# A change to a kernel

A Trainium2 kernel in raw Bass. Each change is traced through the code before it is run; then its result is given, and at the end why.

## The inputs

From the reference program:

~~~python
kernel_name = 'mk_hybrid_d2_jaxref_r8_68a1e7'
~~~

The reference program's inputs, by name, type and shape:

~~~text
L0_attn_a_x: float32 [2, 512, 256]
L0_attn_a_Wq: float32 [256, 2048]
L0_attn_a_Wk: float32 [256, 2048]
L0_attn_a_Wv: float32 [256, 2048]
L0_attn_a_Wo: float32 [2048, 256]
L0_attn_a_betas: float32 [1, 16, 1, 128]
L0_attn_b_Wq: float32 [256, 2048]
L0_attn_b_bq: float32 [2048]
L0_attn_b_Wk: float32 [256, 2048]
L0_attn_b_bk: float32 [2048]
L0_attn_b_Wv: float32 [256, 2048]
L0_attn_b_bv: float32 [2048]
L0_attn_b_Wo: float32 [2048, 256]
L0_attn_b_bo: float32 [256]
L0_ffn_gate_w: float32 [8, 256]
L0_ffn_shared_gate_w: float32 [1, 256]
L0_ffn_shared_gate_up_w: float32 [1408, 256]
L0_ffn_shared_down_w: float32 [256, 704]
L0_ffn_w13: float32 [8, 352, 256]
L0_ffn_w2: float32 [8, 256, 176]
L1_attn_a_Wq: float32 [256, 256]
L1_attn_a_bq: float32 [256]
L1_attn_a_Wk: float32 [64, 256]
L1_attn_a_bk: float32 [64]
L1_attn_a_Wv: float32 [64, 256]
L1_attn_a_bv: float32 [64]
L1_attn_a_Wo: float32 [256, 256]
L1_attn_a_bo: float32 [256]
L1_attn_b_Wq: float32 [256, 256]
L1_attn_b_Wk: float32 [256, 64]
L1_attn_b_Wv: float32 [256, 64]
L1_attn_b_Wout: float32 [256, 256]
L1_ffn_gate_w: float32 [8, 256]
L1_ffn_w1: float32 [8, 256, 352]
L1_ffn_w2: float32 [8, 176, 256]
L1_ffn_sw1: float32 [176, 256]
L1_ffn_sw2: float32 [176, 256]
L1_ffn_sw3: float32 [256, 176]
~~~

## The kernel

This version passes the check below. Parts that the changes do not touch are left out, as marked.

~~~python
import itertools
from contextlib import ExitStack
import concourse.bass as bass
from concourse import mybir
ALU = mybir.AluOpType
ACT = mybir.ActivationFunctionType
AX = mybir.AxisListType
F32 = mybir.dt.float32
F32R = mybir.dt.float32r
BF16 = mybir.dt.bfloat16
U32 = mybir.dt.uint32
P = 128
B, S, D = 2, 512, 256
TOK = B * S
NT = TOK // P
TB = S // P
DC = D // P
HALF = 512
NHALF = TOK // HALF
LN_EPS = 1e-5
NEG = -1e30
N_EXP, TOP_K, INTER = 8, 2, 176
# ... lines 23 to 26 left out
FFN_COLS = W_DOWN + D
def f32(ap):
    return ap.bitcast(F32)
# ... lines 30 to 33 left out
        self.engine, self.sem, self.n = engine, sem, 0
# ... lines 35 to 38 left out
def product(pe, out, stationary, moving, first, last):
    (sh, sl), (mh, ml) = stationary, moving
    pe.matmul(out, sh, mh, start=first, stop=False, skip_group_check=True)
    pe.matmul(out, sh, ml, start=False, stop=False, skip_group_check=True)
    return pe.matmul(out, sl, mh, start=False, stop=last, skip_group_check=True)
# ... lines 44 to 55 left out
    def __init__(self, nc, ctx, sem, name, res, banks, xn=None):
        sb = lambda what, shape: ctx.enter_context(nc.sbuf_tensor(f"{name}_{what}", shape, F32))
        self.res, self.banks = res, banks
# ... lines 59 to 63 left out
        self.normed, self.turned = sem("ln_normed"), sem("ln_turned")
# ... lines 65 to 110 left out
def ffn_stage(nc, name, res, weights, gate_w, owner_is_gated, renormalise):
    n_chunks = weights.shape[0]
    with ExitStack() as ctx:
        sem = ctx.enter_context(Semaphores(nc, name))
        sb = lambda what, shape, dt=F32: ctx.enter_context(nc.sbuf_tensor(f"{name}_{what}", shape, dt))
        banks = [ctx.enter_context(nc.psum_tensor(f"{name}_bank{i}", [P, HALF], F32)) for i in range(8)]
        acc = banks[:4]
        gate_bank = (banks[4], banks[6])
        up_bank = (banks[5], banks[7])
        norm = Norm(nc, ctx, sem, f"{name}_ln", res, [b[:] for b in banks[4:8]])
        w_raw = sb("w_raw", [P, 2, FFN_COLS])
        w_hi, w_lo = sb("w_hi", [P, 2, FFN_COLS], F32R), sb("w_lo", [P, 2, FFN_COLS], F32R)
# ... lines 123 to 125 left out
        probs, row_max, row_sum = sb("probs", [P, NT, N_EXP]), sb("row_max", [P, NT]), sb("row_sum", [P, NT])
# ... lines 127 to 136 left out
        w_loaded = [sem("w_loaded0"), sem("w_loaded1")]
        w_hi_done = [sem("w_hi_done0"), sem("w_hi_done1")]
# ... lines 139 to 143 left out
        exp_done, step = sem("exp_done"), sem("vector_step")
# ... lines 145 to 163 left out
            def split(parity, k, columns, done):
                raw = w_raw[:, parity, columns]
                pool.tensor_tensor(w_hi[:, parity, columns], raw, res.zero[:].broadcast_to(raw.shape),
                                   ALU.add).then_inc(w_hi_done[parity], 1)
                pool.wait_ge(w_hi_done[parity], k)
                pool.tensor_tensor(w_lo[:, parity, columns], raw, f32(w_hi[:, parity, columns]),
                                   ALU.subtract).then_inc(done[parity], 1)
# ... lines 171 to 352 left out
HEADS, DH = 16, 128
GROUP = 4
GROUPS = HEADS // GROUP
WIDE = GROUP * DH
UNIT_OF_ROW = (0, 0, 1, 2)
UNIT_ROWS = ((0, 1), (2,), (3,))
ROW_AT = (0, P, 0, 0)
def wide_stage(nc, name, res, t):
    scale = 1.0 / DH ** 0.5
    with ExitStack() as ctx:
        sem = ctx.enter_context(Semaphores(nc, name))
        sb = lambda what, shape, dt=F32: ctx.enter_context(nc.sbuf_tensor(f"{name}_{what}", shape, dt))
        banks = [ctx.enter_context(nc.psum_tensor(f"{name}_bank{i}", [P, HALF], F32)) for i in range(8)]
        acc, s_bank, t_bank, o_bank, fill_bank = banks[:2], banks[2:4], banks[4:6], banks[6], banks[7]
        ring = (*s_bank, *t_bank)
        norm = Norm(nc, ctx, sem, f"{name}_ln", res, [b[:] for b in ring])
        scratch = sb("scratch", [P, 2 * TB, HALF])
        wq_raw = scratch[:].rearrange("p (c a) n -> p c (a n)", c=DC)
        probs = scratch[:].rearrange("p (u r) n -> p u r n", u=2)
        probs_t = sb("probs_t", [P, TB, HALF])
        wq_hi, wq_lo = sb("wq_hi", [P, DC, HEADS * DH], F32R), sb("wq_lo", [P, DC, HEADS * DH], F32R)
        w_raw = sb("w_raw", [P, 3, DC * WIDE])
        w_hi, w_lo = sb("w_hi", [P, 3, DC * WIDE], F32R), sb("w_lo", [P, 3, DC * WIDE], F32R)
        bq, bk, bv = sb("bq", [P, HEADS]), sb("bk", [P, GROUP]), sb("bv", [P, WIDE])
        bo = sb("bo", [P, D])
        q, k, v = sb("q", [P, B, GROUP * S]), sb("k", [P, B, GROUP, S]), sb("v", [P, B, TB, WIDE])
        neg_max, row_sum = sb("neg_max", [P, 4 * GROUP]), sb("row_sum", [P, 4 * GROUP])
        o_hi, o_lo = sb("o_hi", [P, S], F32R), sb("o_lo", [P, S], F32R)
        wq_loaded, wq_hi_done, wq_split = sem("wq_loaded"), sem("wq_hi_done"), sem("wq_split")
        w_loaded = [sem(f"w_loaded{p}") for p in "kvo"]
        w_hi_done = sem("w_hi_done")
        w_split = [sem(f"w_split{p}") for p in "kvo"]
        bias_loaded, bk_loaded, bv_loaded, bq_scaled = sem("bias_loaded"), sem("bk_loaded"), sem("bv_loaded"), sem("bq_scaled")
        k_ready, v_ready, q_ready = sem("k_ready"), sem("v_ready"), sem("q_ready")
        k_done, v_done, q_done = sem("k_done"), sem("v_done"), sem("q_done")
        scores_ready, max_done, exp_done, inverse_done, probs_done = (
            sem("scores_ready"), sem("max_done"), sem("exp_done"), sem("inverse_done"), sem("probs_done"))
        turned, probs_t_done = sem("turned"), sem("probs_t_done")
        o_ready, o_hi_done, o_lo_done, out_done = sem("o_ready"), sem("o_hi_done"), sem("o_lo_done"), sem("out_done")
        bo_added, acc_read = sem("bo_added"), sem("acc_read")
# ... lines 393 to 399 left out
        def units(engine, unit):
            with engine.Fori(0, GROUPS - 1) as i:
                for b in range(B):
                    unit(i, b, True)
            for b in range(B):
                unit(GROUPS - 1, b, b == 0)
# ... lines 406 to 431 left out
            def split(i):
                for p, used in enumerate((k_ready, v_ready, out_done)):
                    pool.wait_ge(used, B * GROUP * i)
                    pool.wait_ge(w_loaded[p], 16 * i + 16)
                    pool.tensor_tensor(w_hi[:, p, :], w_raw[:, p, :], res.zero[:].broadcast_to([P, DC * WIDE]),
                                       ALU.add).then_inc(w_hi_done, 1)
                    pool.wait_ge(w_hi_done, 3 * i + p + 1)
                    pool.tensor_tensor(w_lo[:, p, :], w_raw[:, p, :], f32(w_hi[:, p, :]),
                                       ALU.subtract).then_inc(w_split[p], 1)
# ... lines 441 to 483 left out
            def scores(b, h, n, u):
                if u == 2:
                    pe.wait_ge(exp_done, 4 * n + 2)
                for r in UNIT_ROWS[u]:
                    to = score_bank(h, r)
                    pe.matmul(to, q[:, b, h * S + r * P:h * S + (r + 1) * P], k[:, b, h, 0:(r + 1) * P],
                              start=r == UNIT_ROWS[u][0], stop=False, skip_group_check=True)
                    last = pe.matmul(to[:, r * P:(r + 1) * P], res.ident_bf[:], res.causal[:],
                                     start=False, stop=True, skip_group_check=True)
                last.then_inc(scores_ready, 1)
            def turn(h, n, u):
                if u == 2:
                    pe.wait_ge(probs_t_done, 3 * n + 1)
                for r in UNIT_ROWS[u]:
                    pe.wait_ge(probs_done, 4 * n + r + 1)
                    for j in range(r + 1):
                        at = ROW_AT[r] + j * P
                        last = pe.transpose(turned_bank(h, u)[:, at:at + P], probs[:, h % 2, r, j * P:(j + 1) * P], res.ident[:])
                last.then_inc(turned, 1)
            def attend(b, h, n):
                pe.wait_ge(probs_t_done, 3 * n + 3)
                for j in range(TB):
                    last = pe.matmul(o_bank[:, j * P:S], v[:, b, j, h * DH:(h + 1) * DH], probs_t[:, j, j * P:S],
                                     start=j == 0, stop=j == TB - 1, skip_group_check=True)
                last.then_inc(o_ready, 1)
            def project_out(h, n):
                pe.wait_ge(o_lo_done, n + 1)
                for j in range(TB):
                    at = slice(j * P, (j + 1) * P)
                    last = product(pe, acc[j // 2][:, j % 2 * D:(j % 2 + 1) * D], (o_hi[:, at], o_lo[:, at]),
                                   (w_hi[:, 2, h * D:(h + 1) * D], w_lo[:, 2, h * D:(h + 1) * D]), h == 0 and j % 2 == 0,
                                   h == GROUP - 1)
                last.then_inc(out_done, 1)
# ... lines 517 to 561 left out
        def _(act):
# ... lines 563 to 568 left out
            def exponentials(h, n, u):
                for r in UNIT_ROWS[u]:
                    act.wait_ge(max_done, 4 * n + max(r, 1) + 1)
                    act.activation(probs[:, h % 2, r, 0:(r + 1) * P], score_bank(h, r), ACT.Exp,
                                   bias=neg_max[:, 4 * h + r:4 * h + r + 1],
                                   accum_out=row_sum[:, 4 * h + r:4 * h + r + 1]).then_inc(exp_done, 1)
            def turned_back(h, n, u):
                act.wait_ge(turned, 3 * n + u + 1)
                for r in UNIT_ROWS[u]:
                    from_ = turned_bank(h, u)[:, ROW_AT[r]:ROW_AT[r] + (r + 1) * P].rearrange("p (j q) -> p j q", q=P)
                    last = act.activation(probs_t[:, 0:r + 1, r * P:(r + 1) * P], from_, ACT.Copy)
                last.then_inc(probs_t_done, 1)
            def unit(i, b, more):
                U = B * i + b
                for h in range(GROUP):
# ... lines 584 to 600 left out
                    act.wait_ge(o_ready, n + 1)
                    act.activation(o_hi[:], o_bank[:], ACT.Copy).then_inc(o_hi_done, 1)
                    next_fill()
                    if follows:
                        exponentials(*after, 2)
# ... lines 606 to 609 left out
            act.wait_ge(wq_split, 1)
            for u in range(3):
                exponentials(0, 0, u)
            units(act, unit)
        @block.vector
        def _(dve):
            norm.vector(dve)
            dve.wait_ge(wq_hi_done, 1)
            dve.tensor_tensor(wq_lo[:], wq_raw, f32(wq_hi[:]), ALU.subtract).then_inc(wq_split, 1)
            dve.wait_ge(bias_loaded, 32)
            dve.tensor_scalar(bq[:], bq[:], scale, None, ALU.mult).then_inc(bq_scaled, 1)
            dve.wait_ge(bq_scaled, 1)
            def evacuated(U, i, b, kind, f, bank):
                if kind == "q":
                    dve.wait_ge(q_ready, 4 * U + f + 1)
                    to = q[:, b, :].rearrange("p (t s) -> p s t", s=HEADS)[:, 4 * f:4 * f + 4, :]
                    dve.scalar_tensor_tensor(to, bank[:].rearrange("p (s t) -> p s t", s=4), scale,
                                             spread(bq[:, 4 * f:4 * f + 4], P), ALU.mult, ALU.add).then_inc(q_done, 1)
                if kind == "v":
                    if f == 0:
                        dve.wait_ge(bv_loaded, 16 * i + 16)
                    dve.wait_ge(v_ready, TB * U + f + 1)
                    dve.tensor_tensor(v[:, b, f, :], bank[:], bv[:], ALU.add).then_inc(v_done, 1)
            def row_max(h, n, u):
                dve.wait_ge(scores_ready, 3 * n + u + 1)
                for r in UNIT_ROWS[u]:
                    dve.tensor_reduce(neg_max[:, 4 * h + r:4 * h + r + 1], score_bank(h, r), AX.X, ALU.max,
                                      negate=True).then_inc(max_done, 1)
            def normalise(h, n, u):
                for r in UNIT_ROWS[u]:
                    one = row_sum[:, 4 * h + r:4 * h + r + 1]
                    dve.wait_ge(exp_done, 4 * n + r + 1)
                    dve.reciprocal(one, one).then_inc(inverse_done, 1)
                    dve.wait_ge(inverse_done, 4 * n + r + 1)
                    mine = probs[:, h % 2, r, 0:(r + 1) * P]
                    dve.tensor_scalar(mine, mine, one, None, ALU.mult).then_inc(probs_done, 1)
            def add_to_stream(U, b):
                dve.wait_ge(out_done, GROUP * (U + 1))
                for a in range(2):
                    two = res.x[:, b * TB + 2 * a:b * TB + 2 * a + 2, :]
                    dve.tensor_tensor(two, acc[a][:].rearrange("p (t d) -> p t d", d=D), two, ALU.add).then_inc(acc_read, 1)
            def unit(i, b, more):
                U = B * i + b
                for h in range(GROUP):
                    n = GROUP * U + h
                    after, follows = ((h + 1) % GROUP, n + 1), more or h + 1 < GROUP
                    fills = fills_of_step(i, b, h) if more else iter(())
                    next_fill = lambda: [evacuated(*x, fill_bank) for x in itertools.islice(fills, 1)]
                    if follows:
                        row_max(*after, 0)
                        row_max(*after, 1)
                        normalise(*after, 0)
                        normalise(*after, 1)
                    next_fill()
                    dve.wait_ge(o_hi_done, n + 1)
                    dve.tensor_tensor(o_lo[:], o_bank[:], f32(o_hi[:]), ALU.subtract).then_inc(o_lo_done, 1)
                    next_fill()
                    if follows:
                        row_max(*after, 2)
                        normalise(*after, 2)
                    next_fill()
                add_to_stream(U, b)
            for g, (kind, f) in enumerate(FILLS):
                evacuated(0, 0, 0, kind, f, ring[g % 4])
            for u in range(3):
                row_max(0, 0, u)
            for u in range(3):
                normalise(0, 0, u)
            dve.wait_ge(bo_added, 1)
            units(dve, unit)
Q_HEADS, KV_HEADS, HD = 16, 4, 16
PER_KV = Q_HEADS // KV_HEADS
SLOT = P // KV_HEADS
GQ_COLS = DC * P + D
GK_COLS = 2 * DC * P
def causal_gqa_stage(nc, name, res, t):
    with ExitStack() as ctx:
        sem = ctx.enter_context(Semaphores(nc, name))
        sb = lambda what, shape, dt=F32: ctx.enter_context(nc.sbuf_tensor(f"{name}_{what}", shape, dt))
        banks = [ctx.enter_context(nc.psum_tensor(f"{name}_bank{i}", [P, HALF], F32)) for i in range(8)]
        acc, s_bank, t_bank, o_bank = banks[:2], banks[2:5], banks[5:7], banks[7]
        norm = Norm(nc, ctx, sem, f"{name}_ln", res, [b[:] for b in banks[2:6]])
        kv_raw = sb("kv_raw", [P, GK_COLS])
        kv_hi, kv_lo = sb("kv_hi", [P, GK_COLS], F32R), sb("kv_lo", [P, GK_COLS], F32R)
        w_raw = sb("w_raw", [P, GQ_COLS])
        w_hi, w_lo = sb("w_hi", [P, GQ_COLS], F32R), sb("w_lo", [P, GQ_COLS], F32R)
        turn_q, turn_k = sb("turn_q", [P, S]), sb("turn_k", [P, S])
        bq, bk, bv, bo = sb("bq", [P, PER_KV]), sb("bk", [P, 1]), sb("bv", [P, P]), sb("bo", [P, D])
# ... lines 698 to 704 stand in the diff
        o_hi, o_lo = sb("o_hi", [P, S], F32R), sb("o_lo", [P, S], F32R)
        loaded, kv_hi_done, kv_split = sem("loaded"), sem("kv_hi_done"), sem("kv_split")
        w_loaded, w_hi_done, wq_split, wo_split = sem("w_loaded"), sem("w_hi_done"), sem("wq_split"), sem("wo_split")
        k_ready, k_done, k_cleared, k_hi_done, k_lo_done = (
            sem("k_ready"), sem("k_done"), sem("k_cleared"), sem("k_hi_done"), sem("k_lo_done"))
        v_ready, v_done = sem("v_ready"), sem("v_done")
        q_ready, q_done, q_hi_done, q_lo_done = sem("q_ready"), sem("q_done"), sem("q_hi_done"), sem("q_lo_done")
        scores_ready, max_done, exp_done, inverse_done, probs_done = (
            sem("scores_ready"), sem("max_done"), sem("exp_done"), sem("inverse_done"), sem("probs_done"))
# ... lines 714 to 726 stand in the diff
            sp.dma_start(kv_raw[:], t["wc_kv"]).then_inc(loaded, 16)
            for to, src in ((bq, "bc_q"), (bk, "bc_k"), (turn_q, "turn_q"), (turn_k, "turn_k")):
# ... lines 729 to 738 stand in the diff
            pool.memset(f32(k_lo[:]), 0.0).then_inc(k_cleared, 1)
            def split(raw, hi, lo, hi_done, value, done):
                pool.tensor_tensor(hi, raw, res.zero[:].broadcast_to(raw.shape), ALU.add).then_inc(hi_done, 1)
                pool.wait_ge(hi_done, value)
                pool.tensor_tensor(lo, raw, f32(hi), ALU.subtract).then_inc(done, 1)
            pool.wait_ge(loaded, 16 * 7)
# ... lines 745 to 758 stand in the diff
            pe.wait_ge(norm.lo_done, NHALF * DC)
            pe.wait_ge(kv_split, 1)
            pair = lambda hi, lo, *at: (hi[(slice(None), *at)], lo[(slice(None), *at)])
            for b in range(B):
                for c in range(DC):
                    last = product(pe, banks[2 + b][:], pair(kv_hi, kv_lo, slice(c * P, (c + 1) * P)),
                                   pair(res.xh, res.xl, c, slice(b * S, (b + 1) * S)), c == 0, c == DC - 1)
                last.then_inc(k_ready, 1)
            for h in range(NHALF):
                for j in range(TB):
                    for c in range(DC):
                        at = slice((h * TB + j) * P, (h * TB + j + 1) * P)
                        last = product(pe, banks[4 + h][:, j * P:(j + 1) * P], pair(res.xh, res.xl, c, at),
# ... lines 772 to 846 stand in the diff
            act.wait_ge(k_cleared, 2)
            for b in range(B):
                act.wait_ge(k_done, b + 1)
# ... lines 850 to 887 stand in the diff
            dve.wait_ge(loaded, 16 * 7)
            for b in range(B):
                dve.wait_ge(k_ready, b + 1)
                dve.scalar_tensor_tensor(k[:, b * S:(b + 1) * S], banks[2 + b][:], bk[:, 0:1], turn_k[:],
                                         ALU.add, ALU.mult).then_inc(k_done, 1)
            for h in range(NHALF):
                dve.wait_ge(v_ready, h + 1)
# ... lines 895 to 947 stand in the diff
    with ExitStack() as ctx:
        sem = ctx.enter_context(Semaphores(nc, name))
        sb = lambda what, shape, dt=F32: ctx.enter_context(nc.sbuf_tensor(f"{name}_{what}", shape, dt))
        banks = [ctx.enter_context(nc.psum_tensor(f"{name}_bank{i}", [P, HALF], F32)) for i in range(8)]
        acc, s_bank, o_bank, sum_bank = banks[:2], banks[2:6], banks[6], banks[7]
        norm = Norm(nc, ctx, sem, f"{name}_ln", res, [b[:] for b in s_bank])
        kv_raw = sb("kv_raw", [P, GK_COLS])
        kv_hi, kv_lo = sb("kv_hi", [P, GK_COLS], F32R), sb("kv_lo", [P, GK_COLS], F32R)
        w_raw = sb("w_raw", [P, PER_KV, GQ_COLS])
        w_hi, w_lo = sb("w_hi", [P, PER_KV, GQ_COLS], F32R), sb("w_lo", [P, PER_KV, GQ_COLS], F32R)
        cos, sin = sb("cos", [P, S]), sb("sin", [P, S])
        half_turn, sum_sel, bv = sb("half_turn", [P, P]), sb("sum_sel", [P, P]), sb("bv", [P, P])
        ones = sb("ones", [P, 2])
        raw = sb("raw", [P, 2, S])
        square = sb("square", [P, 2, S])
        square_sums = sb("square_sums", [P, NT, 2])
        power, rms = sb("power", [P, 2 * NT]), sb("rms", [P, 2, NT])
# ... lines 965 to 967 left out
        k_hi, k_lo = sb("k_hi", [P, KV_HEADS, TOK], F32R), sb("k_lo", [P, KV_HEADS, TOK], F32R)
        q_hi, q_lo = sb("q_hi", [P, S], F32R), sb("q_lo", [P, S], F32R)
        v = sb("v", [P, NT, P])
        exps = sb("exps", [P, 2, KV_HEADS, S])
        o_raw, o = sb("o_raw", [P, S]), sb("o", [P, S])
        o_hi, o_lo = sb("o_hi", [P, S], F32R), sb("o_lo", [P, S], F32R)
        loaded, kv_hi_done, kv_split, w_hi_done, w_split = (
            sem("loaded"), sem("kv_hi_done"), sem("kv_split"), sem("w_hi_done"), sem("w_split"))
# ... lines 976 to 978 left out
        v_ready, v_done, sums_read, rms_step, rms_done = (
            sem("v_ready"), sem("v_done"), sem("sums_read"), sem("rms_step"), sem("rms_done"))
        rms_spread, rms_applied, half_turned, half_read, cos_part, part_done = (
            sem("rms_spread"), sem("rms_applied"), sem("half_turned"), sem("half_read"), sem("cos_part"), sem("part_done"))
        k_hi_done, k_lo_done, q_hi_done, q_lo_done = sem("k_hi_done"), sem("k_lo_done"), sem("q_hi_done"), sem("q_lo_done")
        scores_ready, exp_done, o_ready, o_copied, sum_spread, inverse_done, o_done = (
            sem("scores_ready"), sem("exp_done"), sem("o_ready"), sem("o_copied"), sem("sum_spread"),
            sem("inverse_done"), sem("o_done"))
        o_hi_done, o_lo_done, out_done, acc_read = sem("o_hi_done"), sem("o_lo_done"), sem("out_done"), sem("acc_read")
        pair = lambda hi, lo, *at: (hi[(slice(None), *at)], lo[(slice(None), *at)])
# ... lines 989 to 992 left out
        def _(sp):
            sp.dma_start(kv_raw[:], t["wd_kv"]).then_inc(loaded, 16)
            sp.dma_start(w_raw[:], t["wd_q"].rearrange("c p n -> p c n")).then_inc(loaded, 16)
            for to, src in ((cos, "cos"), (sin, "sin"), (half_turn, "half_turn"), (sum_sel, "sum_sel")):
                sp.dma_start(to[:], t[src]).then_inc(loaded, 16)
            sp.dma_start(bv[:], t["v_ones"].partition_broadcast(P)).then_inc(loaded, 16)
        @block.gpsimd
        def _(pool):
            pool.memset(power[:], -0.5).then_inc(rms_step, 1)
            pool.memset(ones[:], 1.0).then_inc(k_cleared, 1)
            pool.memset(f32(k_hi[:]), 0.0).then_inc(k_cleared, 1)
            pool.memset(f32(k_lo[:]), 0.0).then_inc(k_cleared, 1)
            norm.gpsimd(pool)
            pool.wait_ge(sums_read, 2)
            pool.tensor_scalar(rms[:, 0, :], square_sums[:, :, 0], 1.0 / (Q_HEADS * HD), RMS_EPS, ALU.mult, ALU.add).then_inc(rms_step, 1)
            pool.tensor_scalar(rms[:, 1, :], square_sums[:, :, 1], 1.0 / (KV_HEADS * HD), RMS_EPS, ALU.mult, ALU.add).then_inc(rms_step, 1)
# ... lines 1009 to 1012 left out
            pool.tensor_scalar(rms[:, 0, :], rms[:, 0, :], HD ** -0.5, None, ALU.mult).then_inc(rms_done, 1)
        @block.tensor
        def _(pe):
            norm.tensor(pe)
            pe.wait_ge(norm.lo_done, NHALF * DC)
# ... lines 1018 to 1020 left out
            def sum_squares(m):
                b, f = fills[m]
                pe.wait_ge(fill_squared, m + 1)
                for j in range(TB):
                    at = 2 * ((b * TB + j) * 2 + (f == PER_KV))
                    last = pe.matmul(sum_bank[:, at:at + 2], square[:, m % 2, j * P:(j + 1) * P], ones[:],
                                     start=m == 0 and j == 0, stop=f >= PER_KV - 1, skip_group_check=True)
                last.then_inc(fill_summed, 1)
            for m, (b, f) in enumerate(fills):
                if m >= 4:
                    pe.wait_ge(fill_squared, m - 3)
                for c in range(DC):
                    at = slice(c * P, (c + 1) * P)
                    w = pair(w_hi, w_lo, f, at) if f < PER_KV else pair(kv_hi, kv_lo, at)
                    last = product(pe, s_bank[m % 4][:], w, pair(res.xh, res.xl, c, batch(b)), c == 0, c == DC - 1)
# ... lines 1036 to 1039 left out
            for h in range(NHALF):
                for j in range(TB):
                    for c in range(DC):
                        at = slice((h * TB + j) * P, (h * TB + j + 1) * P)
                        last = product(pe, acc[h][:, j * P:(j + 1) * P], pair(res.xh, res.xl, c, at),
                                       pair(kv_hi, kv_lo, slice((DC + c) * P, (DC + c + 1) * P)),
# ... lines 1046 to 1065 left out
            def clear():
                for bank in acc:
                    pe.matmul(bank[:], res.zeros[:, 0:P], res.zeros[:], start=True, stop=False, skip_group_check=True)
            def attend(b, G, step, j):
                pe.wait_ge(exp_done, 16 * G + 4 * (j + 1))
                if j == 0:
                    pe.wait_ge(o_copied, G)
                for g in range(KV_HEADS):
                    slot = slice(g * SLOT, (g + 1) * SLOT)
                    last = pe.matmul(o_bank[slot, :], v[:, b * TB + j, slot], exps[:, j % 2, g, :],
                                     start=j == 0, stop=j == TB - 1, skip_group_check=True)
                last.then_inc(o_ready, 1)
            def finish(c_static_unused, G):
                pe.wait_ge(o_copied, G + 1)
                pe.wait_ge(o_done, G)
                pe.matmul(sum_bank[:], sum_sel[:], o_raw[:], start=True, stop=True,
                          skip_group_check=True).then_inc(sum_spread, 1)
            def project_out(c, G):
                pe.wait_ge(o_lo_done, G + 1)
                for j in range(TB):
                    wo = (w_hi[:, c, DC * P:GQ_COLS], w_lo[:, c, DC * P:GQ_COLS])
                    last = product(pe, acc[j // 2][:, j % 2 * D:(j % 2 + 1) * D], pair(o_hi, o_lo, slice(j * P, (j + 1) * P)),
                                   wo, False, True)
                last.then_inc(out_done, 1)
            def scores(b, G, j):
                for g in range(KV_HEADS):
                    pe.wait_ge(exp_done, 16 * G + 4 * j + g - 3 if j else 16 * G)
                    product(pe, s_bank[g][:], pair(k_hi, k_lo, g, slice(b * S + j * P, b * S + (j + 1) * P)),
                            pair(q_hi, q_lo, slice(None)), True, True).then_inc(scores_ready, 1)
# ... lines 1095 to 1193 left out
            def split_q(b, c, G):
                dve.wait_ge(q_hi_done, G + 1)
                dve.tensor_tensor(q_lo[:], qk[:, bass.ds(c, 1), batch(b)].rearrange("p a n -> p (a n)"), f32(q_hi[:]),
                                  ALU.subtract).then_inc(q_lo_done, 1)
# ... lines 1198 to 1217 left out
SEG = 64
PAIRS = S // (2 * SEG)
SEGS = S // SEG
CHAINS = B * GROUP
RUN = HEADS
RUNS = S // RUN
MZ = DH + 2
def recurrent_stage(nc, name, res, t):
    scale = 1.0 / DH ** 0.5
    with ExitStack() as ctx:
        sem = ctx.enter_context(Semaphores(nc, name))
        sb = lambda what, shape, dt=F32: ctx.enter_context(nc.sbuf_tensor(f"{name}_{what}", shape, dt))
        memory_bank = [ctx.enter_context(nc.psum_tensor(f"{name}_memory{b}", [P, 2, HALF], F32)) for b in range(B)]
        work = [ctx.enter_context(nc.psum_tensor(f"{name}_work{i}", [P, HALF], F32)) for i in range(4)]
# ... lines 1232 to 1234 left out
        norm = Norm(nc, ctx, sem, f"{name}_ln", res, [w[:] for w in work],
                    read_nat[:].rearrange("p a b n -> p (a b n)")[:, 0:NT * D].rearrange("p (t d) -> p t d", d=D))
        w_raw = sb("w_raw", [P, 3, DC * WIDE])
        w_hi, w_lo = sb("w_hi", [P, 3, DC * WIDE], F32R), sb("w_lo", [P, 3, DC * WIDE], F32R)
# ... lines 1239 to 1247 left out
        probs, probs_t = sb("probs", [P, 2, TB, P]), sb("probs_t", [P, TB, P])
        neg_max, row_sum = sb("neg_max", [P, 2, TB]), sb("row_sum", [P, 2, TB])
        o_hi, o_lo = sb("o_hi", [P, 2, GROUP, CHAINS * RUNS], F32R), sb("o_lo", [P, 2, GROUP, CHAINS * RUNS], F32R)
        gate = sb("gate", [P, HEADS])
        neg_gate, rest_gate = sb("neg_gate", [P, GROUP]), sb("rest_gate", [P, GROUP])
        w_loaded = [sem(f"w_loaded{i}") for i in range(3)]
        w_split = [sem(f"w_split{i}") for i in range(3)]
        x_reloaded, x_stored, x_back = sem("x_reloaded"), sem("x_stored"), sem("x_back")
        w_hi_done, betas_loaded, gate_step, gates_done, mask_step = (
            sem("w_hi_done"), sem("betas_loaded"), sem("gate_step"), sem("gates_done"), sem("mask_step"))
        k_ready, q_ready, kq_copied, kq_read, clipped, sigma_in_order, sigma_done = (
            sem("k_ready"), sem("q_ready"), sem("kq_copied"), sem("kq_read"), sem("clipped"),
            sem("sigma_in_order"), sem("sigma_done"))
        v_ready, v_done, sigma_turned, sigma_k_done = sem("v_ready"), sem("v_done"), sem("sigma_turned"), sem("sigma_k_done")
        delta_set, memory_done, retrieved_ready, inverse_done, delta_done, read_done, update_ready = (
            sem("delta_set"), sem("memory_done"), sem("retrieved_ready"), sem("inverse_done"), sem("delta_done"),
            sem("read_done"), sem("update_ready"))
        scores_ready, max_raw, max_done, exp_done, sum_inverse, probs_done = (
            sem("scores_ready"), sem("max_raw"), sem("max_done"), sem("exp_done"), sem("sum_inverse"), sem("probs_done"))
        turned, probs_t_done, dot_ready, dot_done = sem("turned"), sem("probs_t_done"), sem("dot_ready"), sem("dot_done")
        read_turned, att_done, o_hi_done, o_lo_done, out_done, x_added = (
            sem("read_turned"), sem("att_done"), sem("o_hi_done"), sem("o_lo_done"), sem("out_done"), sem("x_added"))
# ... lines 1270 to 1397 left out
            def scores(G, m):
                if m >= 2:
                    pe.wait_ge(exp_done, TB * CHAINS * G + TB * (m - 1))
                for j in range(TB):
                    at, to = slice(j * P, (j + 1) * P), work[m % 2][:, j * P:(j + 1) * P]
                    pe.matmul(to, q[:, m, at], k[:, m, at], start=j == 0, stop=False, skip_group_check=True)
                    last = pe.matmul(to, res.ident_bf[:], seg_mask[:], start=False, stop=True, skip_group_check=True)
                last.then_inc(scores_ready, 1)
# ... lines 1406 to 1474 left out
            def exponentials(G, m):
                act.wait_ge(max_done, CHAINS * G + m + 1)
                act.wait_ge(turned, CHAINS * G + max(m - 1, 0))
                for j in range(TB):
                    act.activation(probs[:, m % 2, j, :], work[m % 2][:, j * P:(j + 1) * P], ACT.Exp, scale=scale,
                                   bias=neg_max[:, m % 2, j:j + 1],
                                   accum_out=row_sum[:, m % 2, j:j + 1]).then_inc(exp_done, 1)
# ... lines 1482 to 1560 left out
            def normalise(G, m):
                dve.wait_ge(exp_done, TB * CHAINS * G + TB * (m + 1))
                dve.reciprocal(row_sum[:, m % 2, :], row_sum[:, m % 2, :]).then_inc(sum_inverse, 1)
                dve.wait_ge(sum_inverse, CHAINS * G + m + 1)
                dve.tensor_tensor(probs[:, m % 2, :, :], probs[:, m % 2, :, :], spread(row_sum[:, m % 2, :], P),
                                  ALU.mult).then_inc(probs_done, 1)
# ... lines 1567 to 1613 left out
        sb = lambda what, shape, dt=F32: ctx.enter_context(nc.sbuf_tensor(what, shape, dt))
        self.x = sb("x", [P, NT, D])
        self.xh, self.xl = sb("xn_t_hi", [P, DC, TOK], F32R), sb("xn_t_lo", [P, DC, TOK], F32R)
# ... lines 1617 to 1622 left out
def load_stage(nc, res, x, consts):
    with ExitStack() as ctx:
        loaded = ctx.enter_context(nc.semaphore("start_loaded"))
# ... lines 1626 to 1775 left out
~~~

## The check

Each version is built for the chip and then run in the instruction-level simulator with its race detector on. The run must end, and the outputs must be finite and agree with the reference within bounds. A version can fail by a data race, a semaphore race, a deadlock, NaN or inf, wrong values, a read of memory that it has not written, or a refusal by the build. The simulator fills memory that was never written with NaN and refuses most reads of bytes that still belong to an earlier tile. The race detector takes semaphore waits and drains, with what follows from them, as order. Queue order serves between TensorE's matmuls and transposes, except in the row-tile case below; on another engine it does not order a compute instruction's write after an earlier compute instruction's read, whatever the distance. It also counts as data races, when nothing orders them, two engines on one PSUM bank and 32-partition quadrant, reads included; two matmuls from different row tiles of one tiling mode into one bank and quadrant; and two Pool instructions in which different Q7 cores both read or both write the same 16 partitions, the cores being counted from each operand's start partition. A wait on an engine's compute instruction covers its earlier compute instructions. Most reads of SBUF or PSUM bytes last written under another tensor's name are refused, padding included.

## Change 1, to the kernel above

~~~diff
--- before.py
+++ after.py
@@ -698,7 +698,7 @@
         k = sb("k", [P, TOK])
         k_hi, k_lo = sb("k_hi", [P, KV_HEADS, TOK], F32R), sb("k_lo", [P, KV_HEADS, TOK], F32R)
         v = sb("v", [P, NT, P])
-        q, q_hi, q_lo = sb("q", [P, S]), sb("q_hi", [P, S], F32R), sb("q_lo", [P, S], F32R)
+        q, q_hi, q_lo = sb("q", [P, S]), sb("q_hi", [P, B, S], F32R), sb("q_lo", [P, B, S], F32R)
         probs = sb("probs", [P, 2, TB, S])
         probs_t = sb("probs_t", [P, KV_HEADS, TB, S])
         neg_max, row_sum = sb("neg_max", [P, 4 * KV_HEADS]), sb("row_sum", [P, 4 * KV_HEADS])
@@ -714,13 +714,15 @@
         turned, probs_t_done = sem("turned"), sem("probs_t_done")
         o_ready, o_hi_done, o_lo_done, out_done, acc_read = (
             sem("o_ready"), sem("o_hi_done"), sem("o_lo_done"), sem("out_done"), sem("acc_read"))
-        def groups(engine, body, after_batch=None):
+        bo_added = sem("bo_added")
+        def units(engine, unit):
+            with engine.Fori(0, PER_KV - 1) as c:
+                for b in range(B):
+                    unit(c, b, True)
             for b in range(B):
-                with engine.Fori(0, PER_KV - 1) as c:
-                    body(b, c, c + b * PER_KV, b)
-                body(b, PER_KV - 1, (b + 1) * PER_KV - 1, b + 1)
-                if after_batch:
-                    after_batch(b)
+                unit(PER_KV - 1, b, b == 0)
+        def next_heads(b, g, more):
+            return [(b, g + 1)] if g + 1 < KV_HEADS else [(1 - b, 0)] if more else []
         block = ctx.enter_context(nc.Block())
         @block.sync
         def _(sp):
@@ -729,10 +731,9 @@
                 sp.dma_start(to[:], t[src]).then_inc(loaded, 16)
             for to, src in ((bv, "bc_v"), (bo, "bc_o")):
                 sp.dma_start(to[:], t[src].partition_broadcast(P)).then_inc(loaded, 16)
-            for b in range(B):
-                with sp.Fori(0, PER_KV) as c:
-                    sp.wait_ge(wo_split, b * PER_KV + c)
-                    sp.dma_start(w_raw[:], t["wc_q"][bass.ds(c, 1), :, :].rearrange("a p n -> (a p) n")).then_inc(w_loaded, 16)
+            with sp.Fori(0, PER_KV) as c:
+                sp.wait_ge(wo_split, c)
+                sp.dma_start(w_raw[:], t["wc_q"][bass.ds(c, 1), :, :].rearrange("a p n -> (a p) n")).then_inc(w_loaded, 16)
         @block.gpsimd
         def _(pool):
             pool.memset(f32(k_hi[:]), 0.0).then_inc(k_cleared, 1)
@@ -745,14 +746,17 @@
             split(kv_raw[:], kv_hi[:], kv_lo[:], kv_hi_done, 1, kv_split)
             norm.gpsimd(pool)
             wq, wo = slice(0, DC * P), slice(DC * P, GQ_COLS)
-            for b in range(B):
-                with pool.Fori(0, PER_KV) as c:
-                    G = b * PER_KV + c
-                    pool.wait_ge(q_ready, G)
-                    pool.wait_ge(w_loaded, 16 * G + 16)
-                    split(w_raw[:, wq], w_hi[:, wq], w_lo[:, wq], w_hi_done, 2 * G + 1, wq_split)
-                    pool.wait_ge(out_done, G)
-                    split(w_raw[:, wo], w_hi[:, wo], w_lo[:, wo], w_hi_done, 2 * G + 2, wo_split)
+            def split_chunk(c):
+                pool.wait_ge(q_ready, B * c)
+                pool.wait_ge(w_loaded, 16 * c + 16)
+                split(w_raw[:, wq], w_hi[:, wq], w_lo[:, wq], w_hi_done, 2 * c + 1, wq_split)
+                pool.wait_ge(out_done, B * c)
+                split(w_raw[:, wo], w_hi[:, wo], w_lo[:, wo], w_hi_done, 2 * c + 2, wo_split)
+            split_chunk(0)
+            pool.wait_ge(norm.normed, NT)
+            pool.tensor_tensor(res.x[:], res.x[:], bo[:].unsqueeze(1).broadcast_to([P, NT, D]), ALU.add).then_inc(bo_added, 1)
+            with pool.Fori(1, PER_KV) as c:
+                split_chunk(c)
         @block.tensor
         def _(pe):
             norm.tensor(pe)
@@ -772,75 +776,76 @@
                                        pair(kv_hi, kv_lo, slice((DC + c) * P, (DC + c + 1) * P)),
                                        j == 0 and c == 0, c == DC - 1)
                 last.then_inc(v_ready, 1)
-            def project_q(b, G):
-                pe.wait_ge(wq_split, G + 1)
-                pe.wait_ge(exp_done, 16 * G)
-                for c in range(DC):
-                    last = product(pe, s_bank[0][:], pair(w_hi, w_lo, slice(c * P, (c + 1) * P)),
-                                   pair(res.xh, res.xl, c, slice(b * S, (b + 1) * S)), c == 0, c == DC - 1)
+            def project_q(c, b):
+                U = B * c + b
+                pe.wait_ge(wq_split, c + 1)
+                for k in range(DC):
+                    last = product(pe, o_bank[:], pair(w_hi, w_lo, slice(k * P, (k + 1) * P)),
+                                   pair(res.xh, res.xl, k, slice(b * S, (b + 1) * S)), k == 0, k == DC - 1)
                 last.then_inc(q_ready, 1)
-            def scores(b, g, n):
-                pe.wait_ge(exp_done, 4 * n)
-                for unit in UNIT_ROWS:
-                    for r in unit:
-                        to = s_bank[UNIT_OF_ROW[r]][:, ROW_AT[r]:ROW_AT[r] + (r + 1) * P]
-                        product(pe, to, pair(q_hi, q_lo, slice(r * P, (r + 1) * P)),
-                                pair(k_hi, k_lo, g, slice(b * S, b * S + (r + 1) * P)), r == unit[0], False)
-                        last = pe.matmul(to[:, r * P:(r + 1) * P], res.ident_bf[:], res.causal[:],
-                                         start=False, stop=True, skip_group_check=True)
-                    last.then_inc(scores_ready, 1)
-            def turn(g, n):
-                for u, unit in enumerate(UNIT_ROWS):
-                    pe.wait_ge(probs_t_done, 3 * n + (u == 2))
-                    for r in unit:
-                        pe.wait_ge(probs_done, 4 * n + r + 1)
-                        for j in range(r + 1):
-                            at = ROW_AT[r] + j * P
-                            last = pe.transpose(t_bank[u % 2][:, at:at + P], probs[:, g % 2, r, j * P:(j + 1) * P],
-                                                res.ident[:])
-                    last.then_inc(turned, 1)
-            def attend(b, G):
-                pe.wait_ge(o_lo_done, G)
-                pe.wait_ge(probs_t_done, 12 * G + 12)
+            def scores(b, g, n, u):
+                for r in UNIT_ROWS[u]:
+                    to = s_bank[u][:, ROW_AT[r]:ROW_AT[r] + (r + 1) * P]
+                    product(pe, to, pair(q_hi, q_lo, b, slice(r * P, (r + 1) * P)),
+                            pair(k_hi, k_lo, g, slice(b * S, b * S + (r + 1) * P)), r == UNIT_ROWS[u][0], False)
+                    last = pe.matmul(to[:, r * P:(r + 1) * P], res.ident_bf[:], res.causal[:],
+                                     start=False, stop=True, skip_group_check=True)
+                last.then_inc(scores_ready, 1)
+            def turn(g, n, u):
+                if u == 2:
+                    pe.wait_ge(probs_t_done, 3 * n + 1)
+                for r in UNIT_ROWS[u]:
+                    pe.wait_ge(probs_done, 4 * n + r + 1)
+                    for j in range(r + 1):
+                        at = ROW_AT[r] + j * P
+                        last = pe.transpose(t_bank[(3 * g + u) % 2][:, at:at + P], probs[:, g % 2, r, j * P:(j + 1) * P],
+                                            res.ident[:])
+                last.then_inc(turned, 1)
+            def attend(b, U):
+                pe.wait_ge(probs_t_done, 12 * U + 12)
                 for j in range(TB):
                     for g in range(KV_HEADS):
                         slot = slice(g * SLOT, (g + 1) * SLOT)
                         last = pe.matmul(o_bank[slot, j * P:S], v[:, b * TB + j, slot], probs_t[:, g, j, j * P:S],
                                          start=j == 0, stop=j == TB - 1, skip_group_check=True)
                 last.then_inc(o_ready, 1)
-            def project_out(c, G):
-                pe.wait_ge(o_lo_done, G + 1)
-                pe.wait_ge(wo_split, G + 1)
+            def project_out(c, U):
+                pe.wait_ge(o_lo_done, U + 1)
+                pe.wait_ge(acc_read, 2 * U)
+                pe.wait_ge(wo_split, c + 1)
                 for j in range(TB):
                     last = product(pe, acc[j // 2][:, j % 2 * D:(j % 2 + 1) * D], pair(o_hi, o_lo, slice(j * P, (j + 1) * P)),
-                                   pair(w_hi, w_lo, slice(DC * P, GQ_COLS)), False, True)
+                                   pair(w_hi, w_lo, slice(DC * P, GQ_COLS)), j % 2 == 0, True)
                 last.then_inc(out_done, 1)
-            def clear(b):
-                for bank in acc:
-                    pe.matmul(bank[:], res.zeros[:, 0:P], res.zeros[:], start=True, stop=False, skip_group_check=True)
-            def body(b, c, G, next_b):
-                pe.wait_ge(q_lo_done, G + 1)
+            def unit(c, b, more):
+                U = B * c + b
                 for g in range(KV_HEADS):
-                    n = KV_HEADS * G + g
-                    scores(b, g, n)
-                    if g:
-                        turn(g - 1, n - 1)
-                if next_b < B:
-                    project_q(next_b, G + 1)
-                turn(KV_HEADS - 1, KV_HEADS * G + KV_HEADS - 1)
-                attend(b, G)
-                project_out(c, G)
-            def after_batch(b):
-                if b + 1 < B:
-                    pe.wait_ge(acc_read, 2 * (b + 1))
-                    clear(b + 1)
+                    n = KV_HEADS * U + g
+                    if g == 3 and more:
+                        pe.wait_ge(q_lo_done, U + 2)
+                    for u, read in enumerate((2, 3, 4)):
+                        turn(g, n, u)
+                        for b1, g1 in next_heads(b, g, more):
+                            pe.wait_ge(exp_done, 4 * n + read)
+                            scores(b1, g1, n + 1, u)
+                    if g == 0 and b == 1:
+                        project_out(c, U - 1)
+                    if g == 1 and more:
+                        if b == 0:
+                            pe.wait_ge(o_lo_done, U)
+                        project_q(c + b, 1 - b)
+                attend(b, U)
+                if b == 1 or not more:
+                    project_out(c, U)
             pe.wait_ge(k_done, B)
+            pe.wait_ge(v_done, NHALF)
             project_q(0, 0)
-            clear(0)
             pe.wait_ge(k_hi_done, B * KV_HEADS)
             pe.wait_ge(k_lo_done, B * KV_HEADS)
-            pe.wait_ge(v_done, NHALF)
-            groups(pe, body, after_batch)
+            pe.wait_ge(q_lo_done, 1)
+            for u in range(3):
+                scores(0, 0, 0, u)
+            units(pe, unit)
         @block.scalar
         def _(act):
             norm.scalar(act)
@@ -850,38 +855,40 @@
                 for g in range(KV_HEADS):
                     slot, at = slice(g * SLOT, (g + 1) * SLOT), slice(b * S, (b + 1) * S)
                     act.activation(k_hi[slot, g, at], k[slot, at], ACT.Copy).then_inc(k_hi_done, 1)
-            def split_q(G):
-                act.wait_ge(q_done, G + 1)
-                act.wait_ge(scores_ready, 12 * G)
-                act.activation(q_hi[:], q[:], ACT.Copy).then_inc(q_hi_done, 1)
-            def turned_back(g, n):
-                for u, unit in enumerate(UNIT_ROWS):
-                    act.wait_ge(turned, 3 * n + u + 1)
-                    for r in unit:
-                        from_ = t_bank[u % 2][:, ROW_AT[r]:ROW_AT[r] + (r + 1) * P].rearrange("p (j q) -> p j q", q=P)
-                        last = act.activation(probs_t[:, g, 0:r + 1, r * P:(r + 1) * P], from_, ACT.Copy)
-                    last.then_inc(probs_t_done, 1)
-            def body(b, c, G, next_b):
-                act.wait_ge(o_ready, G)
+            def split_q(b, U):
+                act.wait_ge(q_done, U + 1)
+                act.activation(q_hi[:, b, :], q[:], ACT.Copy).then_inc(q_hi_done, 1)
+            def exponentials(g, n, u):
+                for r in UNIT_ROWS[u]:
+                    act.wait_ge(max_done, 4 * n + max(r, 1) + 1)
+                    act.activation(probs[:, g % 2, r, 0:(r + 1) * P], s_bank[u][:, ROW_AT[r]:ROW_AT[r] + (r + 1) * P],
+                                   ACT.Exp, bias=neg_max[:, 4 * g + r:4 * g + r + 1],
+                                   accum_out=row_sum[:, 4 * g + r:4 * g + r + 1]).then_inc(exp_done, 1)
+            def turned_back(g, n, u):
+                act.wait_ge(turned, 3 * n + u + 1)
+                for r in UNIT_ROWS[u]:
+                    from_ = t_bank[(3 * g + u) % 2][:, ROW_AT[r]:ROW_AT[r] + (r + 1) * P].rearrange("p (j q) -> p j q", q=P)
+                    last = act.activation(probs_t[:, g, 0:r + 1, r * P:(r + 1) * P], from_, ACT.Copy)
+                last.then_inc(probs_t_done, 1)
+            def unit(c, b, more):
+                U = B * c + b
                 for g in range(KV_HEADS):
-                    n = KV_HEADS * G + g
-                    act.wait_ge(turned, 3 * n - 3 if g else 3 * n)
-                    for r in range(4):
-                        act.wait_ge(max_done, 4 * n + max(r, 1) + 1)
-                        act.activation(probs[:, g % 2, r, 0:(r + 1) * P],
-                                       s_bank[UNIT_OF_ROW[r]][:, ROW_AT[r]:ROW_AT[r] + (r + 1) * P], ACT.Exp,
-                                       bias=neg_max[:, 4 * g + r:4 * g + r + 1],
-                                       accum_out=row_sum[:, 4 * g + r:4 * g + r + 1]).then_inc(exp_done, 1)
-                    if g:
-                        turned_back(g - 1, n - 1)
-                if next_b < B:
-                    split_q(G + 1)
-                turned_back(KV_HEADS - 1, KV_HEADS * G + KV_HEADS - 1)
-                act.wait_ge(out_done, G)
-                act.wait_ge(o_ready, G + 1)
+                    n = KV_HEADS * U + g
+                    if g == 0:
+                        act.wait_ge(o_ready, U)
+                    if g == 2 and more:
+                        split_q(1 - b, U + 1)
+                    for u in range(3):
+                        turned_back(g, n, u)
+                        for b1, g1 in next_heads(b, g, more):
+                            exponentials(g1, n + 1, u)
+                act.wait_ge(o_ready, U + 1)
+                act.wait_ge(out_done, U)
                 act.activation(o_hi[:], o_bank[:], ACT.Copy).then_inc(o_hi_done, 1)
-            split_q(0)
-            groups(act, body)
+            split_q(0, 0)
+            for u in range(3):
+                exponentials(0, 0, u)
+            units(act, unit)
         @block.vector
         def _(dve):
             norm.vector(dve)
@@ -895,53 +902,71 @@
                 dve.tensor_tensor(v[:, h * TB:(h + 1) * TB, :], banks[4 + h][:].rearrange("p (j n) -> p j n", n=P),
                                   bv[:].unsqueeze(1).broadcast_to([P, TB, P]), ALU.add).then_inc(v_done, 1)
             dve.wait_ge(k_cleared, 2)
-            def rotate_q(c, G):
-                dve.wait_ge(q_ready, G + 1)
-                dve.wait_ge(q_hi_done, G)
-                dve.scalar_tensor_tensor(q[:], s_bank[0][:], bq[:, bass.ds(c, 1)], turn_q[:],
+            def rotate_q(c, b):
+                U = B * c + b
+                dve.wait_ge(q_ready, U + 1)
+                dve.wait_ge(q_hi_done, U)
+                dve.scalar_tensor_tensor(q[:], o_bank[:], bq[:, bass.ds(c, 1)], turn_q[:],
                                          ALU.add, ALU.mult).then_inc(q_done, 1)
-                dve.wait_ge(q_hi_done, G + 1)
-                dve.tensor_tensor(q_lo[:], q[:], f32(q_hi[:]), ALU.subtract).then_inc(q_lo_done, 1)
+            def low_q(b, U):
+                dve.wait_ge(q_hi_done, U + 1)
+                dve.tensor_tensor(q_lo[:, b, :], q[:], f32(q_hi[:, b, :]), ALU.subtract).then_inc(q_lo_done, 1)
             rotate_q(0, 0)
+            low_q(0, 0)
             for b in range(B):
                 for g in range(KV_HEADS):
                     slot, at = slice(g * SLOT, (g + 1) * SLOT), slice(b * S, (b + 1) * S)
                     dve.wait_ge(k_hi_done, b * KV_HEADS + g + 1)
                     dve.tensor_tensor(k_lo[slot, g, at], k[slot, at], f32(k_hi[slot, g, at]),
                                       ALU.subtract).then_inc(k_lo_done, 1)
-            def row_max(g, n, r):
-                dve.wait_ge(scores_ready, 3 * n + UNIT_OF_ROW[r] + 1)
-                dve.tensor_reduce(neg_max[:, 4 * g + r:4 * g + r + 1],
-                                  s_bank[UNIT_OF_ROW[r]][:, ROW_AT[r]:ROW_AT[r] + (r + 1) * P], AX.X, ALU.max,
-                                  negate=True).then_inc(max_done, 1)
-            def normalise(g, n, r):
-                one = row_sum[:, 4 * g + r:4 * g + r + 1]
-                dve.wait_ge(exp_done, 4 * n + r + 1)
-                dve.reciprocal(one, one).then_inc(inverse_done, 1)
-                dve.wait_ge(inverse_done, 4 * n + r + 1)
-                mine = probs[:, g % 2, r, 0:(r + 1) * P]
-                dve.tensor_scalar(mine, mine, one, None, ALU.mult).then_inc(probs_done, 1)
-            def body(b, c, G, next_b):
-                for g in range(KV_HEADS):
-                    n = KV_HEADS * G + g
-                    for r in range(4):
-                        row_max(g, n, r)
-                        if r >= 2:
-                            normalise(g, n, r - 2)
-                    normalise(g, n, 2)
-                    normalise(g, n, 3)
-                if next_b < B:
-                    rotate_q(c + 1 if next_b == b else 0, G + 1)
-                dve.wait_ge(o_hi_done, G + 1)
-                dve.tensor_tensor(o_lo[:], o_bank[:], f32(o_hi[:]), ALU.subtract).then_inc(o_lo_done, 1)
-            def after_batch(b):
-                dve.wait_ge(out_done, (b + 1) * PER_KV)
+            def row_max(g, n, u):
+                dve.wait_ge(scores_ready, 3 * n + u + 1)
+                for r in UNIT_ROWS[u]:
+                    dve.tensor_reduce(neg_max[:, 4 * g + r:4 * g + r + 1], s_bank[u][:, ROW_AT[r]:ROW_AT[r] + (r + 1) * P],
+                                      AX.X, ALU.max, negate=True).then_inc(max_done, 1)
+            def normalise(g, n, u):
+                for r in UNIT_ROWS[u]:
+                    one = row_sum[:, 4 * g + r:4 * g + r + 1]
+                    dve.wait_ge(exp_done, 4 * n + r + 1)
+                    dve.reciprocal(one, one).then_inc(inverse_done, 1)
+                    dve.wait_ge(inverse_done, 4 * n + r + 1)
+                    mine = probs[:, g % 2, r, 0:(r + 1) * P]
+                    dve.tensor_scalar(mine, mine, one, None, ALU.mult).then_inc(probs_done, 1)
+            def add_to_stream(b, U):
+                dve.wait_ge(out_done, U + 1)
                 for a in range(2):
                     two = res.x[:, b * TB + 2 * a:b * TB + 2 * a + 2, :]
                     dve.tensor_tensor(two, acc[a][:].rearrange("p (t d) -> p t d", d=D), two, ALU.add).then_inc(acc_read, 1)
-                    dve.wait_ge(acc_read, 2 * b + a + 1)
-                    dve.tensor_tensor(two, two, bo[:].unsqueeze(1).broadcast_to([P, 2, D]), ALU.add)
-            groups(dve, body, after_batch)
+            def unit(c, b, more):
+                U = B * c + b
+                for g in range(KV_HEADS):
+                    n = KV_HEADS * U + g
+                    following = next_heads(b, g, more)
+                    for b1, g1 in following:
+                        row_max(g1, n + 1, 0)
+                    normalise(g, n, 2)
+                    for b1, g1 in following:
+                        row_max(g1, n + 1, 1)
+                        normalise(g1, n + 1, 0)
+                        row_max(g1, n + 1, 2)
+                        normalise(g1, n + 1, 1)
+                    if g == 1:
+                        if b == 1:
+                            add_to_stream(0, U - 1)
+                        if more:
+                            rotate_q(c + b, 1 - b)
+                    if g == 2 and more:
+                        low_q(1 - b, U + 1)
+                dve.wait_ge(o_hi_done, U + 1)
+                dve.tensor_tensor(o_lo[:], o_bank[:], f32(o_hi[:]), ALU.subtract).then_inc(o_lo_done, 1)
+                if b == 1:
+                    add_to_stream(1, U)
+            for u in range(3):
+                row_max(0, 0, u)
+            for u in range(2):
+                normalise(0, 0, u)
+            dve.wait_ge(bo_added, 1)
+            units(dve, unit)
 RMS_EPS = 1e-6
 FILLS = PER_KV + 1
 def rms_gqa_stage(nc, name, res, t):
~~~

### Trace

1. Hunks in order.
 - `q_hi`, `q_lo` grow from `[P, S]` to `[P, B, S]`.
 - `groups` gives way to `units` and `next_heads`; semaphore `bo_added` is new.
 - SP loads each `wc_q` chunk once instead of twice.
 - Pool: `split_chunk(c)` counts per chunk, and a Pool add of `bo` into `res.x` increments `bo_added`.
 - TensorE: `project_q` moves to `o_bank` (bank 7), `scores` and `turn` go per unit row, `t_bank[(3 * g + u) % 2]` (banks 5, 6) replaces `t_bank[u % 2]`, `clear` goes, and `project_out` starts its own groups.
 - ScalarE: turned-back copies and exponentials interleave.
 - VectorE: row maxima, normalisation, `rotate_q`, `low_q` and `add_to_stream` are reordered.

2. Space. `q_hi` and `q_lo` add 2 KiB each per partition. The stage's printed tensors come to about 120 KiB (`probs_t` 32, `k_hi` plus `k_lo` 32, `probs` 16), plus 24 KiB for `res.x`, `res.xh` and `res.xl`. That is far from 208 KiB, so the growth is harmless.

3. Weight chunks. `units` runs U = 0..5 in the loop, then U = 6 (`more` true) and U = 7 (`more` false). In U = 2c+b, `project_q(c + b, 1 - b)` produces unit 2(c+b)+(1-b): 1 for U = 0, 2 for U = 1, 7 for U = 6. It waits for `wq_split` at c+b+1. Pool overwrites the wq half after `q_ready` >= 2c, when both batches of the earlier chunk are projected, and the wo half after `out_done` >= 2c. SP reloads `w_raw` after `wo_split` >= c. Does this form a cycle? Chunk 1 needs `wo_split` 1 and `q_ready` 2, the latter from unit 0; `project_q(1, 0)` comes in unit 1. The counts close.

4. Pool's bias add. `bo` is covered by `pool.wait_ge(loaded, 16 * 7)`, as there are seven loads. It writes `res.x` after `norm.normed` reaches NT. The lines that increment `normed` are left out, so that bound cannot be checked. VectorE waits for `bo_added` before `units`, so `add_to_stream` follows it.

5. Initial banks. `scores(0, 0, 0, u)` writes banks 2, 3, 4. Banks 2 and 3 are read by VectorE for k (`k_done` >= 2 waited) and bank 4 for v (`v_done` >= 2 waited). These close.

6. `o_bank`. `project_q` overwrites what the `o_lo` subtraction of unit U-1 read. For b = 0, `pe.wait_ge(o_lo_done, U)` stands in front. For b = 1, `project_out(c, U - 1)` at g == 0 waited for the same count. Before `attend(b, U)`, the wait `q_lo_done` >= U+2 at g == 3 follows `rotate_q`'s read. Ordered.

7. `q_hi[:, 1 - b]` is written by ScalarE at g == 2 of unit U; its last readers are unit U-1's scores, whose exponentials ScalarE ran through `max_done`. `q_lo` likewise trails `q_hi_done`. Ordered.

8. `acc`. In `project_out`, `j % 2 == 0` with the first k-product gives one bit clear per bank; j odd uses fresh columns of the same bank with start false, so it overwrites where bits are clear, as the Trainium skill's PSUM page describes. `pe.wait_ge(acc_read, 2 * U)` holds because `add_to_stream` makes two increments per unit: unit 1's `project_out` waits for 2, met by `add_to_stream(0, 0)` at g == 1. Closed.

9. Liveness, n = 0. VectorE prepares probs rows 0, 1, 2 of head 0 and TensorE turns u = 0, waits for `exp_done` 2 and issues scores(1, 0). VectorE's `row_max(1, 0)` then `normalise(0, 2)` give `probs_done` 4. `turn(0, 2)` needs that and `probs_t_done` 1, which ScalarE gives first. `rotate_q` at g == 1 waits on `project_q` at g == 1, which waits for nothing later. No cycle.

10. Transpose banks. Number a turn K = 3n+u. As n = 4U+g, parity of 3g+u equals parity of K, so turn K reuses the bank of turn K-2. ScalarE's `turned_back` for K-2 must have ended, i.e. `probs_t_done` >= K-1. For u == 2, K-1 = 3n+1, exactly the wait printed. For u = 0 and u = 1 no wait on `probs_t_done` is printed; the old `pe.wait_ge(probs_t_done, 3 * n + (u == 2))` is gone. Does another wait imply it?

11. Take U = 0, g = 1, n = 1, u = 0: K = 3, bank `t_bank[1]`. Its previous occupant is K = 1, `turn(0, 0, 1)`, read by `turned_back(0, 0, 1)`. ScalarE's order is: `turned_back(0,0,0)`, `exponentials(1,1,0)` (`exp_done` 5, 6), `turned_back(0,0,1)`, `exponentials(1,1,1)` (7), `turned_back(0,0,2)`, `exponentials(1,1,2)` (8).
 TensorE's waits before `turn(1, 1, 0)` writes are: `probs_t_done` >= 1 (from `turn(0,0,2)`), `exp_done` >= 4, then `probs_done` >= 5 and 6. `probs_done` 6 comes from `normalise(1, 1, 0)`, which waits for `exp_done` >= 6. That covers ScalarE through `exponentials(1,1,0)` and no further; `turned_back(0,0,1)` comes after it.

12. Could VectorE carry the missing order? Before `normalise(1, 1, 0)` it ran `row_max(1,1,0)`, `normalise(0,0,2)` (`exp_done` >= 4) and `row_max(1,1,1)` (on `scores_ready` 5, from TensorE itself). None involves ScalarE beyond `exp_done` 6. `project_q` sits after g == 1's turns, and `attend` with `probs_t_done` 12U+12 only at the end of a unit, so it protects only the step from g = 3 to the next g = 0.

13. The u = 1 case, n = 1: K = 4 in `t_bank[0]`, previously K = 2, read by `turned_back(0,0,2)`. TensorE waits for `probs_done` 7, hence `exp_done` 7, which stands before `turned_back(0,0,2)` on ScalarE. The intervening scores wait asks for `exp_done` 6. Unordered too.

14. The wide stage has the same form of `turn`, but its `attend` waits for `probs_t_done` 3n+3 at each head, which supplies what is missing here. So the resemblance does not close the suspicion.

15. Forecast. TensorE transposes into a bank that ScalarE may still be reading, with no semaphore path between them, at the second head of the first unit. In time ScalarE may usually be ahead, but the detector judges by order. The counts elsewhere close without a deadlock, so a data race on PSUM banks 5 and 6 is expected first.

Verdict before the run: it fails with a data race (chance of passing: 6 in 100).

### Result

The version failed with a data race.

~~~text
PsumBankConflict: PSUM bank conflict (core 0): PE WRITE(s4_bank6) and the earlier Activation READ(s4_bank6) both use PSUM bank 6, partitions 0-31, and nothing orders them: the earlier instruction is Activation instruction #1128 and engine PE is only synchronized with Activation instructions through #1126.
Prior Instruction I-7544 : ACT Activation wait:S[s4_turned]>=R[Activation_tmp_7541] out=[dt.float32@s4_probs_t_set+256:[[8192, 128], [512, 3], [1, 128]]] in=[dt.float32@s4_bank6_set:[[512, 128], [1, 384]], 0, 1, 0] func=ActivationFunctionType.Copy  update:S[s4_probs_t_done]++1
Current Instruction I-6709 :  PE Matmult wait:S[s4_probs_done]>=R[PE_tmp_6706] out=[dt.float32@s4_bank6_set:[[512, 128], [1, 128]]] in=[dt.float32@ident_set:[[128, 128], [1, 128]], dt.float32@s4_probs_set+2048:[[4096, 128], [1, 128]]] start_tensor_calc=True stop_tensor_calc=True is_transpose=True tile_size=(128, 128) tile_position=(0, 0) 
~~~

## Trying a fix

Step 11 found it. The write to `s4_bank6` from `s4_probs_set+2048` is `turn(1, 1, 0)`; Activation #1128, reading 384 columns into `s4_probs_t_set+256`, is `turned_back(0, 0, 1)`. PE is ordered only through #1126. A repair can supply `probs_t_done` waits for `u` 0 and 1 (steps 10, 13).

~~~diff
--- before.py
+++ after.py
@@ -793,6 +793,5 @@
                 last.then_inc(scores_ready, 1)
             def turn(g, n, u):
-                if u == 2:
-                    pe.wait_ge(probs_t_done, 3 * n + 1)
+                pe.wait_ge(probs_t_done, 3 * n + (u == 2))
                 for r in UNIT_ROWS[u]:
                     pe.wait_ge(probs_done, 4 * n + r + 1)
~~~

The bounds become 3n, 3n and 3n+1 against the needed 3n-1, 3n and 3n+1, so every bank reuse is ordered. The new risk is a cycle: ScalarE reaches `turned_back(g-1, n-1, 2)` after `exponentials(g, n, 1)`, which needs only scores and row maxima issued before `turn(g, n, 0)`. No cycle follows. The other banks and buffers also recount cleanly; the left-out lines behind `normed` remain the main doubt. Chance of passing: 88 in 100.

The patched version passed the check.

The pass confirms that `3 * n + (u == 2)` orders the reuse of both transpose banks. It cures the fault with more order than needed: at `u` = 0 the bank needs 3n-1, and 3n also puts the write after the copy of turn K-1, which reads the other bank. "which needs only scores and row maxima" is false: `row_max(g, n, 1)` also follows `normalise(g-1, n-1, 2)`, though no cycle results. The patched version was not run on a chip.

## Why change 1 failed

The deciding rule, in the check and the Trainium skill's PSUM page, is that two engines on one bank and quadrant must be ordered. That page says an overlap on the chip raises an error and colliding readers mostly get wrong data, so a run on a chip can go wrong too. Before the change, `pe.wait_ge(probs_t_done, 3 * n + (u == 2))` stood before every transposed unit and covered every `u`.

The trace in hindsight. Steps 10 and 11 decided it. One detail of step 11 is false: "TensorE's waits before `turn(1, 1, 0)` writes are: ... `probs_done` >= 5 and 6". The first write, row 0, follows only the wait for 5, hence `exp_done` 5; the 6 stands before row 1. The race holds either way. The second place, step 13 (K = 4 against the copy of K = 2), recounts correctly but was not reported by a run of its own; the patched version closes it with `probs_t_done` >= 3. Step 4 left the bound on `norm.normed` open, resting on left-out lines. The patched version keeps that wait, and its pass shows no fault there in the simulator.

To carry over. When a per-unit wait on a double-buffered PSUM bank is dropped because units are interleaved, number the bank's uses K and check that each write is ordered after the reader of K-2 by a semaphore wait or a drain, or by what follows from one, at every unit and not only the last. Of the reader's engine's own compute, a wait on another product of that engine covers only what it issued up to that product.
